# First-batch row scaling shared between ScalarE and VectorE, and a single wide reciprocal in the closing block

A Trainium2 kernel in raw Bass, reviewed for correctness before it was run.

## The reference

~~~python
import numpy as np
import jax
import jax.numpy as jnp
def _softmax(x, axis=-1):
    return jax.nn.softmax(x, axis=axis)
def _gelu(x):
    return jax.nn.gelu(x, approximate=True)
def _silu(x):
    return jax.nn.silu(x)
def _sigmoid(x):
    return jax.nn.sigmoid(x)
def _layernorm(x, axis=-1, eps=1e-5):
    m = jnp.mean(x, axis=axis, keepdims=True)
    v = jnp.var(x, axis=axis, keepdims=True)
    return (x - m) / jnp.sqrt(v + eps)
def _scatter_add(tgt, idx, src, axis=0):
    return tgt.at[idx].add(src)
def _segment_sum(src, seg, n):
    return jax.ops.segment_sum(src, seg, n)
kernel_name = 'mk_conv_seq_d1_conv_nchw64_aabca4'
def setup_inputs(seed: int = 0):
    np.random.seed(seed)
    _w = jnp.asarray
    def _rec_inputs():
        import jax
        import jax.numpy as jnp
        _gk = jax.random.key(seed)
        x = -0.0009438 + 1 * jax.random.normal(jax.random.fold_in(_gk, 1), (2, 64, 96, 96), jnp.float32)
        return x
    x = _rec_inputs()
    def _L0_conv_setup():
        import jax, jax.numpy as jnp
        import numpy as np
        from jax import lax
        EPS = 1e-05
        def group_norm1(x, g, b):
            mu = jnp.mean(x, axis=(1, 2, 3), keepdims=True)
            var = jnp.var(x, axis=(1, 2, 3), keepdims=True)
            xn = (x - mu) * lax.rsqrt(var + EPS)
            return xn * g[None, :, None, None] + b[None, :, None, None]
        def dwconv(x, w, b):
            C = x.shape[1]
            k = w.shape[-1]
            p = k // 2
            out = lax.conv_general_dilated(x, w, (1, 1), [(p, p), (p, p)], dimension_numbers=('NCHW', 'OIHW', 'NCHW'), feature_group_count=C)
            return out + b[None, :, None, None]
        def conv1x1(x, w, b):
            return jnp.einsum('oc,bchw->bohw', w, x) + b[None, :, None, None]
        key = jax.random.key(seed)
        ks = jax.random.split(key, 10)
        B, C, H, W = (2, 64, 96, 96)
        s = 0.05
        return {'x': jax.random.normal(ks[0], (B, C, H, W), jnp.float32), 'n1_g': jnp.ones((C,), jnp.float32), 'n1_b': jnp.zeros((C,), jnp.float32), 'w3': jax.random.normal(ks[1], (C, 1, 3, 3), jnp.float32) * s, 'b3': jnp.zeros((C,), jnp.float32), 'w5': jax.random.normal(ks[2], (C, 1, 5, 5), jnp.float32) * s, 'b5': jnp.zeros((C,), jnp.float32), 'w7': jax.random.normal(ks[3], (C, 1, 7, 7), jnp.float32) * s, 'b7': jnp.zeros((C,), jnp.float32), 'gate_w': jax.random.normal(ks[4], (C, C), jnp.float32) * s, 'gate_b': jnp.zeros((C,), jnp.float32), 'proj_w': jax.random.normal(ks[5], (C, C), jnp.float32) * s, 'proj_b': jnp.zeros((C,), jnp.float32), 'n2_g': jnp.ones((C,), jnp.float32), 'n2_b': jnp.zeros((C,), jnp.float32), 'q_w': jax.random.normal(ks[6], (C, C), jnp.float32) * s, 'q_b': jnp.zeros((C,), jnp.float32), 'k_w': jax.random.normal(ks[7], (C, C), jnp.float32) * s, 'k_b': jnp.zeros((C,), jnp.float32), 'v_w': jax.random.normal(ks[8], (C, C), jnp.float32) * s, 'v_b': jnp.zeros((C,), jnp.float32)}
    _L0_conv_all = _L0_conv_setup()
    _L0_conv_in = {k: v for k, v in _L0_conv_all.items() if k in ('n1_g', 'n1_b', 'w3', 'b3', 'w5', 'b5', 'w7', 'b7', 'gate_w', 'gate_b', 'proj_w', 'proj_b', 'n2_g', 'n2_b', 'q_w', 'q_b', 'k_w', 'k_b', 'v_w', 'v_b', )}
    del _L0_conv_all
    return {
        "x": x,
        "L0_conv_n1_g": _L0_conv_in["n1_g"],
        "L0_conv_n1_b": _L0_conv_in["n1_b"],
        "L0_conv_w3": _L0_conv_in["w3"],
        "L0_conv_b3": _L0_conv_in["b3"],
        "L0_conv_w5": _L0_conv_in["w5"],
        "L0_conv_b5": _L0_conv_in["b5"],
        "L0_conv_w7": _L0_conv_in["w7"],
        "L0_conv_b7": _L0_conv_in["b7"],
        "L0_conv_gate_w": _L0_conv_in["gate_w"],
        "L0_conv_gate_b": _L0_conv_in["gate_b"],
        "L0_conv_proj_w": _L0_conv_in["proj_w"],
        "L0_conv_proj_b": _L0_conv_in["proj_b"],
        "L0_conv_n2_g": _L0_conv_in["n2_g"],
        "L0_conv_n2_b": _L0_conv_in["n2_b"],
        "L0_conv_q_w": _L0_conv_in["q_w"],
        "L0_conv_q_b": _L0_conv_in["q_b"],
        "L0_conv_k_w": _L0_conv_in["k_w"],
        "L0_conv_k_b": _L0_conv_in["k_b"],
        "L0_conv_v_w": _L0_conv_in["v_w"],
        "L0_conv_v_b": _L0_conv_in["v_b"],
    }
def reference(x, L0_conv_n1_g, L0_conv_n1_b, L0_conv_w3, L0_conv_b3, L0_conv_w5, L0_conv_b5, L0_conv_w7, L0_conv_b7, L0_conv_gate_w, L0_conv_gate_b, L0_conv_proj_w, L0_conv_proj_b, L0_conv_n2_g, L0_conv_n2_b, L0_conv_q_w, L0_conv_q_b, L0_conv_k_w, L0_conv_k_b, L0_conv_v_w, L0_conv_v_b):
    import jax
    import jax.numpy as jnp
    def _L0_conv_ref(x, n1_g, n1_b, w3, b3, w5, b5, w7, b7, gate_w, gate_b, proj_w, proj_b, n2_g, n2_b, q_w, q_b, k_w, k_b, v_w, v_b):
        import jax, jax.numpy as jnp
        import numpy as np
        from jax import lax
        EPS = 1e-05
        def group_norm1(x, g, b):
            mu = jnp.mean(x, axis=(1, 2, 3), keepdims=True)
            var = jnp.var(x, axis=(1, 2, 3), keepdims=True)
            xn = (x - mu) * lax.rsqrt(var + EPS)
            return xn * g[None, :, None, None] + b[None, :, None, None]
        def dwconv(x, w, b):
            C = x.shape[1]
            k = w.shape[-1]
            p = k // 2
            out = lax.conv_general_dilated(x, w, (1, 1), [(p, p), (p, p)], dimension_numbers=('NCHW', 'OIHW', 'NCHW'), feature_group_count=C)
            return out + b[None, :, None, None]
        def conv1x1(x, w, b):
            return jnp.einsum('oc,bchw->bohw', w, x) + b[None, :, None, None]
        B, C, H, W = x.shape
        h = group_norm1(x, n1_g, n1_b)
        f = dwconv(h, w3, b3) + dwconv(h, w5, b5) + dwconv(h, w7, b7)
        g = jax.nn.sigmoid(conv1x1(f, gate_w, gate_b))
        x = x + conv1x1(f * g, proj_w, proj_b)
        h = group_norm1(x, n2_g, n2_b)
        N = H * W
        q = conv1x1(h, q_w, q_b).reshape(B, C, N).transpose(0, 2, 1)
        k = conv1x1(h, k_w, k_b).reshape(B, C, N)
        v = conv1x1(h, v_w, v_b).reshape(B, C, N).transpose(0, 2, 1)
        scale = C ** (-0.5)
        attn = jax.nn.softmax(jnp.einsum('bnc,bcm->bnm', q, k) * scale, axis=-1)
        out = jnp.einsum('bnm,bmc->bnc', attn, v)
        out = out.transpose(0, 2, 1).reshape(B, C, H, W)
        return x + out
    def _gn(v, G=32, eps=1e-5):
        B_, C_, H_, W_ = v.shape
        g = v.reshape(B_, G, C_ // G, H_, W_)
        m = jnp.mean(g, axis=(2, 3, 4), keepdims=True)
        s = jnp.var(g, axis=(2, 3, 4), keepdims=True)
        return ((g - m) / jnp.sqrt(s + eps)).reshape(v.shape)
    def _ln_c(v, eps=1e-6):
        m = jnp.mean(v, axis=1, keepdims=True)
        s = jnp.var(v, axis=1, keepdims=True)
        return (v - m) / jnp.sqrt(s + eps)
    def _ln_t(v, eps=1e-5):
        m = jnp.mean(v, axis=-1, keepdims=True)
        s = jnp.var(v, axis=-1, keepdims=True)
        return (v - m) / jnp.sqrt(s + eps)
    def _to_tokens(v):
        B_, C_, H_, W_ = v.shape
        return v.reshape(B_, C_, H_ * W_).transpose(0, 2, 1)
    def _from_tokens(t, like):
        B_, C_, H_, W_ = like.shape
        return t.transpose(0, 2, 1).reshape(B_, C_, H_, W_)
    x = _L0_conv_ref(x, L0_conv_n1_g, L0_conv_n1_b, L0_conv_w3, L0_conv_b3, L0_conv_w5, L0_conv_b5, L0_conv_w7, L0_conv_b7, L0_conv_gate_w, L0_conv_gate_b, L0_conv_proj_w, L0_conv_proj_b, L0_conv_n2_g, L0_conv_n2_b, L0_conv_q_w, L0_conv_q_b, L0_conv_k_w, L0_conv_k_b, L0_conv_v_w, L0_conv_v_b)
    return x
_drawn_inputs = setup_inputs
def setup_inputs(seed=0):
    import zlib
    import numpy as np
    out = dict(_drawn_inputs(seed))
    spreads = {'L0_conv_n1_g': (1.0, 0.6),
     'L0_conv_n1_b': (0.0, 0.8),
     'L0_conv_b3': (0.0, 0.365),
     'L0_conv_b5': (0.0, 0.359),
     'L0_conv_b7': (0.0, 0.417),
     'L0_conv_gate_b': (0.0, 0.8),
     'L0_conv_proj_b': (0.0, 0.1),
     'L0_conv_n2_g': (1.0, 0.6),
     'L0_conv_n2_b': (0.0, 0.1),
     'L0_conv_q_b': (0.0, 0.8),
     'L0_conv_k_b': (0.0, 0.8),
     'L0_conv_v_b': (0.0, 0.1)}
    factors = {'L0_conv_gate_w': 6.101, 'L0_conv_q_w': 5.974, 'L0_conv_k_w': 5.855}
    for name, (base, spread) in spreads.items():
        noise = np.random.default_rng([zlib.crc32(name.encode()), seed]).standard_normal(out[name].shape)
        drawn = base * np.exp(spread * noise) if base else spread * noise
        out[name] = jnp.asarray(drawn.astype(out[name].dtype))
    for name, factor in factors.items():
        out[name] = (out[name] * factor).astype(out[name].dtype)
    return out
~~~

## The kernel before

This version passed the check below.

Parts that the change does not touch are left out, as marked.

~~~python
from contextlib import ExitStack
import numpy as np
import concourse.bass as bass
from concourse import mybir
F32 = mybir.dt.float32
F16 = mybir.dt.float16
ALU = mybir.AluOpType
ACT = mybir.ActivationFunctionType
AX = mybir.AxisListType
RMAX = bass.bass_isa.ReduceOp.max
B, C, H, W = 2, 64, 96, 96
P = 128
N = H * W
HR = H // 2
NHALF = HR * W
EPS = 1e-5
CH = 512
HCH = CH // 2
NCH = NHALF // CH
NBLK = N // CH
NPAIR = N // (2 * P)
NQT = CH // P
NVIS = NQT * NCH
GP = 4
NG = NPAIR // GP
NSLOT = 8
H_ACT, H_DVE = 2, 3
KW = 7
PAD = KW // 2
WINDOWS, GRP = 4, 32
WROWS = H // WINDOWS
WIN = WROWS + 2 * PAD
BIAS_ROW = WIN
XW = W + 2 * PAD
GROUPS, COLS = 4, 4
NK = C // GROUPS
NSET = NK // COLS
WN = WINDOWS * W
TAP_COLS = NK * KW
BAND_ROWS = 4
BAND_GROUPS = WROWS // BAND_ROWS
K_ROWS = KW + 1
AHEAD = 4
ROW_SUMS = 6
RECS = 8
SEEDED = (0, 1)
QK_TOP = 2.0 ** 14
ROUNDING = 1.0 + 2.0 ** -10
ONE = 2.0 ** 14
M_ROW = 1.0 / (ONE * 64)
def program(nc, x, x_rows, conv_w, per_row, per_channel, matrices, matrices_t, out):
    with ExitStack() as ctx:
        def sb(name, shape, dt=F32):
            return ctx.enter_context(nc.sbuf_tensor(name, shape, dt))
        def sem(name):
            return ctx.enter_context(nc.semaphore(name))
        def flat(t):
            return t.rearrange("p a b -> p (a b)")
        f_dram = nc.dram_tensor("f_scratch", (B, C, N), F32, kind="Internal").ap()
# ... lines 60 to 69 left out
        WG, WP, WV, WQ, WK = range(5)
# ... lines 71 to 75 left out
        N_XR, N_BANDS = B * NK * WINDOWS * XW, TAP_COLS * WROWS
        N_E, N_Q = NSLOT * 2 * CH, NHALF
        arena = sb("arena", [P, N_E + 2 * N_Q + NHALF])
        xr = arena[:, 0:N_XR].rearrange("p (b k w x) -> p b k w x", b=B, k=NK, w=WINDOWS)
        bands = arena[:, N_XR:N_XR + N_BANDS].rearrange("p (m r) -> p m r", r=WROWS)
        E = arena[:, 0:N_E].rearrange("p (s t c) -> p s t c", s=NSLOT, t=2)
        QQ = arena[:, N_E:N_E + N_Q].bitcast(F16).rearrange("p (h n) -> p h n", h=2)
        KK = arena[:, N_E + N_Q:N_E + 2 * N_Q].bitcast(F16).rearrange("p (h n) -> p h n", h=2)
# ... lines 84 to 86 left out
        N_QS = 2 * 3 * CH // 2
        QS = arena2[:, 0:N_QS].bitcast(F16).rearrange("p (s k c) -> p s k c", s=2, k=3)
        accA = arena2[:, N_QS:N_QS + 2 * CH].rearrange("p (s c) -> p s c", s=2)
        accB = arena2[:, N_QS + 2 * CH:N_QS + 3 * CH]
        N_SHIFT, N_W = WROWS * GRP, GROUPS * TAP_COLS
# ... lines 92 to 100 left out
        var = sb("var", [P, 3])
        aff1 = sb("aff1", [P, B, 2, NK])
        aff = sb("aff", [P, 2])
        spread = sb("spread", [P, 2])
        reach = sb("reach", [P, 2])
        mean_abs = sb("mean_abs", [P, 1])
        grec = sb("grec", [P, 1])
        bnd = sb("bnd", [P, 10])
        one16 = sb("one16", [P, P], F16)
        QM = sb("QM", [P, 2, CH], F16)
        mseed = sb("mseed", [P, 2, CH])
        mxp = sb("mxp", [P, NQT, NCH])
        m4 = sb("m4", [P, NQT])
        negm = sb("negm", [P, NQT, P], F16)
        accS = sb("accS", [P, CH])
        pva = sb("pva", [P, HCH])
        pvb = sb("pvb", [P, HCH])
        pvt = sb("pvt", [P, HCH])
        rsum = sb("rsum", [P, HCH])
        rec = sb("rec", [P, HCH])
        xst = sb("xst", [P, 2, HCH])
        ot = sb("ot", [P, 2, HCH])
        V = vals[:].rearrange("p (t h c) -> p t h c", h=2, c=C)
        T = E[:, 0:2, :, :].rearrange("p a b c -> p (a b) c")
        gs = E[:, 2:4, :, :].rearrange("p a b c -> p (a b) c")
        QH, QL, KH, KL = QQ[:, 0, :], QQ[:, 1, :], KK[:, 0, :], KK[:, 1, :]
        ps = ctx.enter_context(nc.psum_tensor("ps", [P, 8, CH], F32))
        S_BANK, MX_BANK, ACC_BANK, SUM_BANK = 0, 4, 6, 7
        GS_PAIRS = 4
        STAT_BANK = 3
        STAT1_BANK = (7, 3)
        PROJ_BANK = 2
        prm_in = sem("prm_in")
        mat_in = sem("mat_in")
        x_ready = sem("x_ready")
        xr_in = [[sem(f"xr_in{b}{q}") for q in range(NSET)] for b in range(B)]
        cw_in = sem("cw_in")
        f_in = sem("f_in")
        f_out = [sem("f_out0"), sem("f_out1")]
        shifts_ready = sem("shifts_ready")
        rowp_in = sem("rowp_in")
        rows_scaled = sem("rows_scaled")
        wsum_ready = sem("wsum_ready")
        core_ready = sem("core_ready")
        bands_ps = sem("bands_ps")
        bands_out = sem("bands_out")
        bn1_done = sem("bn1_done")
        xr_ready = sem("xr_ready")
        conv_ps = sem("conv_ps")
        conv_out = sem("conv_out")
        const_ready = sem("const_ready")
        pool_step = sem("pool_step")
        dve_step = sem("dve_step")
        nat_in = sem("nat_in")
        wmax_ready = sem("wmax_ready")
        wstat_ready = sem("wstat_ready")
        bn_done = sem("bn_done")
        m4_done = sem("m4_done")
        norm_done = sem("norm_done")
# ... lines 160 to 162 left out
        root_ready = sem("root_ready")
        aff_ready = sem("aff_ready")
        gate_ready = sem("gate_ready")
        sig_ready = sem("sig_ready")
# ... lines 167 to 198 left out
        rs_copied = sem("rs_copied")
        rec_ready = sem("rec_ready")
        pv_summed = sem("pv_summed")
        acc_free = sem("acc_free")
# ... lines 203 to 205 left out
        QK_CHUNKS = [(0, 0)] + [(1, c) for c in range(NCH)] + [(0, c) for c in range(1, NCH)]
        ITEMS = QK_CHUNKS + [(2, g) for g in range(NCH)]
        LOOK = 3
        LATE = 2
        ITEM_BANK = (2, 3, 6)
        FIRST_MX = (0, 4)
# ... lines 212 to 214 left out
        BESIDE = 2 * NSET - 2
# ... lines 216 to 223 left out
        SEEDS = sum(is_seeded(SEEDED[0], p) for p in range(NPAIR))
# ... lines 225 to 230 left out
        def _(sp):
# ... lines 232 to 234 left out
            def load_rows(b):
                for q in range(NSET):
                    at = slice(COLS * q, COLS * q + COLS)
                    sp.dma_start(xr[:, b, at, :, :], x_rows[b, :, at, :, :]).then_inc(xr_in[b][q], 16)
            def put_convolved(b, q):
                s = NSET * b + q
# ... lines 241 to 258 left out
            for h in (0, 1):
                at = slice(C * h, C * h + C)
                sp.dma_start(wT[at, :, at], matrices_t[:, :, :]).then_inc(mat_in, 16)
                sp.dma_start(wnat[at, :, at], matrices[:, :, :]).then_inc(nat_in, 16)
            load_x(0)
            sp.wait_ge(bands_ps, BAND_GROUPS)
# ... lines 265 to 272 left out
            for q in range(NSET - 1):
                put_convolved(1, q)
            def stage_queries(at, half):
                for part, of in ((0, QH), (1, QL)):
                    for h in (0, 1):
                        sp.dma_start(QS[C * h:C * h + C, half, part, :], of[C * half:C * half + C, bass.ds(at, CH)]
                                     ).then_inc(qs_in[half], 16)
            def stage_max_queries(at, half):
                for h in (0, 1):
                    sp.dma_start(QM[C * h:C * h + C, half, :], QH[C * half:C * half + C, bass.ds(at, CH)]
                                 ).then_inc(qm_in[half], 16)
            def first_queries(b):
# ... lines 285 to 290 left out
                stage_queries(0, 0)
            def pixels(at, half, h):
                return bass.ds(at + half * NHALF + h * HCH, HCH)
            def attend(b, i, par, store, queries=True, max_queries=True):
# ... lines 295 to 310 left out
                if store:
                    store_out(b, i - 1, before, par)
            def store_out(b, i, at, par):
                sp.wait_ge(o_ready, blk(b, 2 * i + par) + 2)
                for h in (0, 1):
# ... lines 316 to 341 left out
        def _(pool):
# ... lines 343 to 366 left out
            for k in range(NSET):
                for e, w in enumerate((0, WINDOWS - 1)):
                    pool.wait_ge(rows_scaled, NK + COLS * (k + 1))
                    at = xr[:, 1, COLS * k:COLS * k + COLS, w, PAD:PAD + W]
                    nc.gpsimd.tensor_tensor(at, at, edges[:, e:e + 1].unsqueeze(2).to_broadcast([P, COLS, W]), ALU.mult
                                            ).then_inc(xr_ready, 1)
            def add_a(n, p):
                e = E[:, slot_of(n % 2, p), 0, :]
                pool.wait_ge(e_ready, NPAIR * n + p + 2)
                pool.wait_ge(adda_free, NSLOT + NPAIR * n + p)
                nc.gpsimd.tensor_tensor(accA[:, n % 2, :], accA[:, n % 2, :], e, ALU.add).then_inc(adda_free, 1)
            def first_a(n):
                pool.wait_ge(e_ready, NPAIR * n + 3)
                nc.gpsimd.tensor_tensor(accA[:, n % 2, :], E[:, slot_of(n % 2, 0), 0, :], E[:, slot_of(n % 2, 1), 0, :],
                                        ALU.add).then_inc(adda_free, 2)
            def total(n):
                pool.wait_ge(adda_free, NSLOT + NPAIR * (n + 1))
                pool.wait_ge(accb_out, n + 1)
                if n:
                    pool.wait_ge(rs_ready, n)
                nc.gpsimd.tensor_tensor(accS[:], accA[:, n % 2, :], accB[:], ALU.add).then_inc(sum_ready, 1)
            def fill_source(n):
                pool.wait_ge(m_ready, n + 1)
                nc.gpsimd.tensor_scalar(mseed[:, n % 2, :], QS[:, n % 2, 2, :], ONE * C, None, ALU.mult).then_inc(mseed_ready, 1)
            def attend(b, j):
                n = blk(b, j)
# ... lines 393 to 396 left out
                for p in range(2, NPAIR):
                    add_a(n, p)
                    if j and p == 12:
                        pool.wait_ge(acc_free, 4 * n)
                        if n > 1:
                            pool.wait_ge(o_ready, n)
                        nc.gpsimd.tensor_tensor(pvt[:], pva[:], pvb[:], ALU.add).then_inc(pv_summed, 1)
                    if j and p == 28:
                        pool.wait_ge(rec_ready, RECS * n)
                        pool.wait_ge(pv_summed, n)
                        nc.gpsimd.tensor_tensor(pvt[:], pvt[:], rec[:], ALU.mult).then_inc(norm_done, 1)
            for b in range(B):
                for c in range(NCH):
                    pool.wait_ge(sig_ready, NCH * b + c + 1)
                    at = f[:, c * CH:(c + 1) * CH]
                    nc.gpsimd.tensor_tensor(at, at, gs[:, c % 3, :], ALU.mult).then_inc(fg_ready, 1)
                pool.wait_ge(spread_ready, b + 1)
                nc.gpsimd.partition_all_reduce(reach[:], spread[:], P, RMAX).then_inc(reach_ready, 1)
                for c, (which, chunk) in enumerate(QK_CHUNKS):
                    n = 2 * NCH * b + c
                    cols = slice(chunk * CH, (chunk + 1) * CH)
                    hi, lo = ((QH, QL), (KH, KL))[which]
                    pool.wait_ge(t_ready, n + 1)
# ... lines 420 to 425 left out
        def _(act):
            act.sem_inc(e_ready, 1)
            def exponentials(n, p):
# ... lines 429 to 434 left out
                nc.scalar.activation(flat(E[:, slot_of(n % 2, p), :, :]),
                                     flat(ps[:, S_BANK + 2 * buf:S_BANK + 2 * buf + 2, :]),
                                     ACT.Exp, scale=bnd[:, 6:7]).then_inc(e_ready, 1)
            def move_pv(n, parts=((0, 0), (0, 1), (1, 0), (1, 1))):
                act.wait_ge(pv_free, NSLOT + NPAIR * (n + 1))
                if n:
                    act.wait_ge(pv_summed, n)
                for k, h in parts:
                    nc.scalar.activation((pva, pvb)[k][C * h:C * h + C, :],
                                         ps[C * k:C * k + C, ACC_BANK, h * HCH:(h + 1) * HCH], ACT.Copy).then_inc(acc_free, 1)
            def copy_row_sums(n, bank):
                act.wait_ge(rs_ready, n + 1)
                if n:
                    act.wait_ge(rec_ready, RECS * n)
                nc.scalar.activation(rsum[:], ps[:, bank, 0:HCH], ACT.Copy).then_inc(rs_copied, 1)
            def widen_maxima(n):
                act.wait_ge(m4_done, n + 1)
# ... lines 452 to 471 left out
                        seed(b, j, p + 2)
                    if p == 1 and j:
                        move_pv(n - 1, ((0, 0), (0, 1)))
                        act.wait_ge(acc_free, 4 * n - 1)
                        move_pv(n - 1, ((1, 0),))
                    if p == NPAIR - 3 and j + 1 < NBLK:
                        widen_maxima(n + 1)
                    if p == NPAIR - 1 and j + 1 < NBLK:
                        place_maxima(n + 1)
            def root(n):
                act.wait_ge(var_ready, n + 1)
                nc.scalar.activation(var[:, 1:2], var[:, 0:1], ACT.Sqrt).then_inc(root_ready, 1)
            def scale_rows(b, k):
                at = xr[:, b, k, :, PAD:PAD + W]
                nc.scalar.activation(at, at, ACT.Identity, bias=aff1[:, b, 1, k:k + 1], scale=aff1[:, b, 0, k:k + 1]
                                     ).then_inc(rows_scaled, 1)
            def take_bands(i):
                act.wait_ge(bands_ps, i + 1)
                nc.scalar.activation(bands[:, :, BAND_ROWS * i:BAND_ROWS * i + BAND_ROWS].rearrange("p m r -> p r m"),
                                     ps[:, i, 0:BAND_ROWS * TAP_COLS].rearrange("p (r m) -> p r m", r=BAND_ROWS), ACT.Copy
                                     ).then_inc(bands_out, 1)
            for i in range(BAND_GROUPS):
                take_bands(i)
            for b in range(B):
                root(b)
                act.wait_ge(aff_ready, b + 1)
                for k in range(NK):
                    scale_rows(b, k)
            for b in range(B):
                if b:
                    act.wait_ge(adda_free, NSLOT + pair0(b, 0) - GS_PAIRS)
                    act.wait_ge(addb_free, NSLOT + pair0(b, 0) - GS_PAIRS)
                for c in range(NCH):
                    n = NCH * b + c
                    act.wait_ge(gate_ready, n + 1)
                    if c >= 3:
                        act.wait_ge(fg_ready, n - 2)
                    nc.scalar.activation(gs[:, c % 3, :], ps[:, c % 2, :], ACT.Sigmoid,
                                         bias=prm[:, GB:GB + 1]).then_inc(sig_ready, 1)
                    if b and c in (1, 2):
                        move_pv(blk(b, 0) - 1, ((c - 1, 0), (c - 1, 1)))
                    if b and c == 3:
                        copy_row_sums(blk(b, 0) - 1, MX_BANK + 1)
                if b == 0:
                    act.wait_ge(conv_ps, BESIDE + 1)
                    act.wait_ge(f_out[BESIDE % 2], 16 * COLS * (BESIDE // 2))
                    nc.scalar.activation(evac[:, BESIDE % 2, :, :], ps[:, 4:8, 0:WN], ACT.Copy).then_inc(conv_out, 1)
                act.wait_ge(x1_spread, b + 1)
                nc.scalar.activation(spread[:, 1:2], spread[:, 1:2], ACT.Sqrt).then_inc(spread_ready, 1)
                root(B + b)
                act.wait_ge(aff_ready, B + b + 1)
                for c in range(H_ACT):
                    nc.scalar.activation(f[:, c * CH:(c + 1) * CH], x1[:, c * CH:(c + 1) * CH], ACT.Identity, bias=aff[:, 1:2],
                                         scale=aff[:, 0:1]).then_inc(h_act, 1)
                act.wait_ge(scale_ready, b + 1)
# ... lines 527 to 550 left out
        def _(dve):
# ... lines 552 to 559 left out
            def row_masks():
                chain(nc.vector.tensor_reduce(fold[:], ident[:].rearrange("p (g i) -> p i g", g=GROUPS), AX.X, ALU.add))
                nc.vector.tensor_reduce(edges[:, 0:1], fold[:, 0:PAD], AX.X, ALU.add)
                nc.vector.tensor_reduce(edges[:, 1:2], fold[:, WROWS + PAD:WIN], AX.X, ALU.add)
                chain(nc.vector.tensor_reduce(edges[:, 2:3], fold[:, PAD:PAD + WROWS], AX.X, ALU.add))
                chain(nc.vector.tensor_scalar(edges[:, 0:2], edges[:, 0:2], -1.0, 1.0, ALU.mult, ALU.add))
                nc.vector.tensor_scalar(core[:], ones[:], edges[:, 2:3], None, ALU.mult).then_inc(core_ready, 1)
            def joint_kernel():
                dve.wait_ge(cw_in, 16)
                r = slice(0, K_ROWS)
                chain(nc.vector.tensor_tensor(wsum[r, :], wraw[r, 0, :], wraw[r, 1, :], ALU.add))
                nc.vector.tensor_tensor(wsum[r, :], wsum[r, :], wraw[r, 2, :], ALU.add).then_inc(wsum_ready, 1)
            def weight_norms():
                dve.wait_ge(nat_in, 32)
                dve.wait_ge(prm_in, 16)
                for k in (0, 1):
                    nc.vector.tensor_reduce(wstat[:, k:k + 1], wnat[:, k, :], AX.X, ALU.add,
                                            apply_absolute_value=True)
                    nc.vector.tensor_reduce(wstat[:, 2 + k:3 + k], prm[:, QB + k:QB + k + 1], AX.X, ALU.max,
# ... lines 579 to 582 left out
            def moments(n, share, gamma=None):
                bank = STAT1_BANK[n] if n < B else STAT_BANK
                dve.wait_ge(st_ps, 2 * n + 1)
                chain(nc.vector.tensor_scalar(tot[:], ps[:, bank, 0:2], share, None, ALU.mult))
                chain(nc.vector.tensor_tensor(dev[:, 0:1], mv[:, 0:1], tot[:, 0:1], ALU.subtract))
                nc.vector.tensor_tensor(dev[:, 1:2], dev[:, 0:1], dev[:, 0:1], ALU.mult).then_inc(st_in, 1)
                nc.vector.tensor_reduce(mean_abs[:], tot[:, 0:1], AX.X, ALU.max, apply_absolute_value=True)
                chain(nc.vector.tensor_scalar(tot[:, 0:1], tot[:, 0:1], -1.0, None, ALU.mult))
                dve.wait_ge(st_ps, 2 * n + 2)
                chain(nc.vector.scalar_tensor_tensor(out=tot[:, 1:2], in0=ps[:, bank, 2:3], scalar=share,
                                                     in1=tot[:, 1:2], op0=ALU.mult, op1=ALU.add))
                nc.vector.tensor_scalar(var[:, 0:1], tot[:, 1:2], EPS, None, ALU.add).then_inc(var_ready, 1)
                dve.wait_ge(root_ready, n + 1)
                chain(nc.vector.reciprocal(tot[:, 1:2], var[:, 1:2]))
                if gamma is not None:
                    nc.vector.tensor_tensor(grec[:], prm[:, gamma:gamma + 1], tot[:, 1:2], ALU.mult)
                chain(nc.vector.scalar_tensor_tensor(out=var[:, 2:3], in0=var[:, 0:1], scalar=tot[:, 1:2], in1=tot[:, 1:2],
                                                     op0=ALU.mult, op1=ALU.mult))
                chain(nc.vector.tensor_scalar(var[:, 2:3], var[:, 2:3], -0.5, 1.5, ALU.mult, ALU.add))
                if gamma is not None:
                    nc.vector.tensor_tensor(aff[:, 0:1], grec[:], var[:, 2:3], ALU.mult)
                chain(nc.vector.tensor_tensor(tot[:, 1:2], tot[:, 1:2], var[:, 2:3], ALU.mult))
            def norm(n, gamma, beta):
                moments(n, 1.0 / P, gamma)
                nc.vector.scalar_tensor_tensor(out=aff[:, 1:2], in0=aff[:, 0:1], scalar=tot[:, 0:1], in1=prm[:, beta:beta + 1],
                                               op0=ALU.mult, op1=ALU.add).then_inc(aff_ready, 1)
            def row_stats(b):
                for k in range(NK):
                    if k % COLS == 0:
                        dve.wait_ge(xr_in[b][k // COLS], 16)
                    nc.vector.bn_stats(bn1[:, k, :], xr[:, b, k, :, PAD:PAD + W]).then_inc(bn1_done, 1)
                dve.wait_ge(bn1_done, NK * (b + 1))
                nc.vector.bn_aggr(mv[:], flat(bn1[:])).then_inc(st_in, 1)
            def row_norm(b):
                dve.wait_ge(rowp_in, 16)
                moments(b, 1.0 / H)
                chain(nc.vector.tensor_scalar(aff1[:, b, 0, :], rowp[:, 0, :], tot[:, 1:2], None, ALU.mult))
                nc.vector.scalar_tensor_tensor(out=aff1[:, b, 1, :], in0=aff1[:, b, 0, :], scalar=tot[:, 0:1],
                                               in1=rowp[:, 1, :], op0=ALU.mult, op1=ALU.add).then_inc(aff_ready, 1)
            def mask_rows(k):
                dve.wait_ge(rows_scaled, COLS * (k + 1))
                for e, w in enumerate((0, WINDOWS - 1)):
                    at = xr[:, 0, COLS * k:COLS * k + COLS, w, PAD:PAD + W]
                    nc.vector.tensor_scalar(at, at, edges[:, e:e + 1], None, ALU.mult).then_inc(xr_ready, 1)
            def take_convolved(s):
                dve.wait_ge(conv_ps, s + 1)
                if s >= 2:
                    dve.wait_ge(f_out[s % 2], 16 * COLS * (s // 2))
                nc.vector.tensor_copy(evac[:, s % 2, :, :], ps[:, conv_bank(s):conv_bank(s) + 4, 0:WN]).then_inc(conv_out, 1)
            def reduce_max(m, v, bank=MX_BANK):
                if v == 0 and m:
                    dve.wait_ge(m4_done, m // NVIS)
                dve.wait_ge(mx_ready, m + 1)
                nc.vector.reduce_max(flat(mxp[:])[:, v:v + 1], flat(ps[:, bank:bank + 2, :]), AX.X).then_inc(mx_free, 1)
            def maxima(n):
                dve.wait_ge(mx_free, 1 + NVIS * (n + 1))
                if n:
                    dve.wait_ge(nm_ready, n)
                nc.vector.reduce_max(m4[:], mxp[:], AX.X).then_inc(m4_done, 1)
            def add_b(n, p):
                e = E[:, slot_of(n % 2, p), 1, :]
                dve.wait_ge(e_ready, NPAIR * n + p + 2)
                if p == 1:
                    nc.vector.tensor_tensor(ps[:, SUM_BANK, :], E[:, slot_of(n % 2, 0), 1, :], e, ALU.add).then_inc(addb_free, 2)
                else:
                    dve.wait_ge(addb_free, NSLOT + NPAIR * n + p)
                    nc.vector.tensor_tensor(ps[:, SUM_BANK, :], ps[:, SUM_BANK, :], e, ALU.add).then_inc(addb_free, 1)
            def sums_out(n):
                dve.wait_ge(addb_free, NSLOT + NPAIR * (n + 1))
                if n:
                    dve.wait_ge(sum_ready, n)
                nc.vector.tensor_copy(accB[:], ps[:, SUM_BANK, :]).then_inc(accb_out, 1)
                dve.wait_ge(accb_out, n + 1)
            def reciprocals(n, k):
                dve.wait_ge(rs_copied, n + 1)
                if n:
                    dve.wait_ge(norm_done, n)
                at = slice(k * HCH // RECS, (k + 1) * HCH // RECS)
                nc.vector.reciprocal(rec[:, at], rsum[:, at]).then_inc(rec_ready, 1)
            def move_last_pv(n):
                dve.wait_ge(pv_free, NSLOT + NPAIR * (n + 1))
                if n:
                    dve.wait_ge(pv_summed, n)
                nc.vector.tensor_copy(pvb[C:P, :], ps[C:P, ACC_BANK, HCH:CH]).then_inc(acc_free, 1)
            def sum_pv(n):
                dve.wait_ge(acc_free, 4 * (n + 1))
                dve.wait_ge(o_ready, n + 1)
                nc.vector.tensor_tensor(pvt[:], pva[:], pvb[:], ALU.add).then_inc(pv_summed, 1)
            def normalize(n):
                dve.wait_ge(rec_ready, RECS * (n + 1))
                dve.wait_ge(pv_summed, n + 1)
                nc.vector.tensor_tensor(pvt[:], pvt[:], rec[:], ALU.mult).then_inc(norm_done, 1)
            def write_out(b, j):
                n = blk(b, j)
                done = (b * (NBLK // 2) + j // 2) * 32
                dve.wait_ge(norm_done, n + 1)
                dve.wait_ge(xst_ready[j % 2], done + 32)
                dve.wait_ge(o_stored[j % 2], done + 32)
                nc.vector.scalar_tensor_tensor(out=ot[:, j % 2, :], in0=pvt[:], scalar=prm[:, VB:VB + 1],
                                               in1=xst[:, j % 2, :], op0=ALU.add, op1=ALU.add).then_inc(o_ready, 1)
            def attend(b, j):
                n = blk(b, j)
                if j:
                    move_last_pv(n - 1)
                for p in range(NPAIR):
                    if p < NPAIR - AHEAD:
                        if j + 1 < NBLK:
                            if j:
                                reduce_max(NVIS * (n + 1) + AHEAD + p, AHEAD + p)
                            else:
                                v = p + p // 8
                                reduce_max(NVIS * (n + 1) + v, v)
                    elif j + 2 < NBLK:
                        v = p - (NPAIR - AHEAD)
                        reduce_max(NVIS * (n + 2) + v, v)
                    if p + 1 < NPAIR:
                        add_b(n, p + 1)
                    if j == 0 and p < NPAIR - AHEAD and p % 8 == 7:
                        reduce_max(NVIS * (n + 1) + p + p // 8 + 1, p + p // 8 + 1)
                    if p == NPAIR - AHEAD - 1 and j + 1 < NBLK:
                        maxima(n + 1)
                    if j:
                        if 11 <= p < 11 + 2 * RECS and p % 2:
                            reciprocals(n - 1, (p - 11) // 2)
                        if p == 32:
                            write_out(b, j - 1)
                sums_out(n)
            joint_kernel()
            dve.wait_ge(const_ready, 4)
            row_masks()
            row_stats(0)
            row_norm(0)
            for k in range(NSET):
                mask_rows(k)
            row_stats(1)
            take_convolved(0)
            row_norm(1)
            nc.vector.tensor_copy(ident16[:], ident[:]).then_inc(const_ready, 1)
            weight_norms()
            for s in range(1, BESIDE):
                take_convolved(s)
            for b in range(B):
                def x1_stats(c):
                    dve.wait_ge(x1_ready, NCH * b + c + 1)
                    at = x1[:, c * CH:(c + 1) * CH]
                    nc.vector.bn_stats(bn[:, c, :], at).then_inc(bn_done, 1)
                for c in range(NCH):
                    n = NCH * b + c
                    dve.wait_ge(proj_ready, n + 1)
                    if c == 0:
                        dve.wait_ge(x_ready, 32 * (b + 1))
                    at = x1[:, c * CH:(c + 1) * CH]
                    nc.vector.scalar_tensor_tensor(out=at, in0=ps[:, PROJ_BANK + c % 2, :], scalar=prm[:, PB:PB + 1],
                                                   in1=xs[:, c * CH:(c + 1) * CH], op0=ALU.add,
                                                   op1=ALU.add).then_inc(x1_ready, 1)
                    if c:
                        x1_stats(c - 1)
                    if b and c in (4, 5):
                        for k in range(RECS // 2 * (c - 4), RECS // 2 * (c - 3)):
                            reciprocals(blk(b, 0) - 1, k)
                    if b and c == 6:
                        sum_pv(blk(b, 0) - 1)
# ... lines 745 to 753 left out
                def normalize_x1(first, last):
                    at = slice(first * CH, last * CH)
                    nc.vector.tensor_scalar(f[:, at], x1[:, at], aff[:, 0:1], aff[:, 1:2], ALU.mult, ALU.add).then_inc(h_dve, 1)
                dve.wait_ge(aff_ready, B + b + 1)
                normalize_x1(H_ACT, H_ACT + H_DVE)
                dve.wait_ge(reach_ready, b + 1)
                dve.wait_ge(wmax_ready, 1)
                chain(nc.vector.scalar_tensor_tensor(out=bnd[:, 0:1], in0=reach[:, 0:1], scalar=mean_abs[:], in1=reach[:, 1:2],
                                                     op0=ALU.add, op1=ALU.add))
                chain(nc.vector.scalar_tensor_tensor(out=bnd[:, 0:1], in0=bnd[:, 0:1], scalar=tot[:, 1:2], in1=wmax[:, 4:5],
                                                     op0=ALU.mult, op1=ALU.mult))
                chain(nc.vector.tensor_tensor(bnd[:, 1:2], bnd[:, 0:1], wmax[:, 5:6], ALU.add))
                chain(nc.vector.scalar_tensor_tensor(out=bnd[:, 2:4], in0=wmax[:, 0:2], scalar=bnd[:, 1:2],
                                                     in1=wmax[:, 2:4], op0=ALU.mult, op1=ALU.add))
                chain(nc.vector.tensor_scalar(bnd[:, 2:4], bnd[:, 2:4], 1e-12, ROUNDING / QK_TOP, ALU.max, ALU.mult))
                chain(nc.vector.reciprocal(bnd[:, 4:6], bnd[:, 2:4]))
                nc.vector.tensor_tensor(bnd[:, 7:9], bnd[:, 4:6], prm[:, QB:QB + 2], ALU.mult).then_inc(scale_ready, 1)
                chain(nc.vector.tensor_tensor(bnd[:, 6:7], bnd[:, 2:3], bnd[:, 3:4], ALU.mult))
                chain(nc.vector.tensor_scalar(bnd[:, 6:7], bnd[:, 6:7], C ** -0.5, None, ALU.mult))
                if b == 0:
                    take_convolved(BESIDE + 1)
                normalize_x1(H_ACT + H_DVE, NCH)
                for c in range(NVIS):
                    kc, qt = divmod(c, NQT)
                    reduce_max(NVIS * blk(b, 0) + c, NCH * qt + kc, FIRST_MX[c % 2])
                maxima(blk(b, 0))
                for j in range(NBLK):
                    attend(b, j)
            n = blk(B - 1, NBLK - 1)
            for k in range(RECS):
                reciprocals(n, k)
            sum_pv(n)
            normalize(n)
            write_out(B - 1, NBLK - 1)
        @block.tensor
        def _(pe):
            pe.sem_inc(pv_free, NSLOT)
            def stats(n, of, bank=STAT_BANK, between=None):
                pe.wait_ge(st_in, n + 1)
                nc.tensor.matmul(ps[:, bank, 0:2], of[:], mv[:], start=True, stop=True).then_inc(st_ps, 1)
                if between is not None:
                    between()
                pe.wait_ge(st_in, n + 2)
                nc.tensor.matmul(ps[:, bank, 2:3], of[:], dev[:, 1:2], start=True, stop=True).then_inc(st_ps, 1)
            def scores(par, p, peers, seeds=None):
                if peers is not None:
                    pe.wait_ge(e_ready, peers + 1)
                keys = slice(p * P, (p + 1) * P)
                terms = ((KH[:, keys], 0), (KL[:, keys], 0), (KH[:, keys], 1), (one16[:], 2))
                if seeds is not None:
                    pe.wait_ge(seeded, seeds)
                    terms = terms[:3]
                for k, (of, part) in enumerate(terms):
                    for t in (0, 1):
                        rows = slice(C * t, C * t + C)
                        a = nc.tensor.matmul(ps[:, S_BANK + 2 * (p % 2) + t, :], of[rows], QS[rows, par, part, :],
                                             start=(k == 0 and seeds is None), stop=(k == len(terms) - 1),
                                             skip_group_check=True)
                a.then_inc(s_ready, 1)
            def weigh(par, p, n):
# ... lines 814 to 818 left out
            def max_scores(half, qt, kc, m, bank=MX_BANK):
                for t in (0, 1):
                    rows = slice(C * t, C * t + C)
                    a = nc.tensor.matmul(ps[:, bank + t, :], QM[rows, half, qt * P:(qt + 1) * P],
                                         KH[rows, kc * CH:(kc + 1) * CH], start=True, stop=True)
# ... lines 824 to 831 left out
            def row_sums(n, bank):
                pe.wait_ge(sum_ready, n + 1)
                for h in (0, 1):
                    a = nc.tensor.matmul(ps[C * h:C * h + C, bank, 0:HCH], ones[:, 0:C],
                                         accS[:, h * HCH:(h + 1) * HCH], start=True, stop=True)
                a.then_inc(rs_ready, 1)
            def attend(b, i, par, first=False, looks=2):
# ... lines 839 to 854 left out
                for p in range(0, NPAIR, 2):
# ... lines 856 to 860 left out
                    if p + 2 < NPAIR:
                        if p == ROW_SUMS + 2 and not first:
                            pe.wait_ge(rs_copied, n)
                        scores(par, p + 2, n0 + p + 1)
# ... lines 865 to 870 left out
                    visit(p + 1)
                    if p == 0 and not first:
                        pe.wait_ge(acc_free, 4 * n)
                    weigh(par, p, n0 + p)
# ... lines 875 to 1009 left out
def kernel(**inputs):
# ... lines 1011 to 1015 left out
    columns = [np.tile(raw[n], 2)[:, None] for n in both]
# ... lines 1017 to 1042 left out
    for name, a in given.items():
        arrays[f"in_{name}"] = a = np.ascontiguousarray(a)
        args.append(nc.dram_tensor(f"in_{name}", a.shape, mybir.dt.from_np(a.dtype), kind="ExternalInput").ap())
    out = nc.dram_tensor("out", (B, C, N), F32, kind="ExternalOutput").ap()
# ... lines 1047 to 1050 left out
~~~

## The change

The first batch's group-norm rows were all scaled by ScalarE while VectorE waited to mask them. VectorE now scales rows 2 and 3 itself, as soon as `aff1` is ready, and counts them on the same `rows_scaled` semaphore, so the first convolution can start sooner. At the end of the kernel, the eight reciprocal slices become one instruction that adds `RECS` to `rec_ready`. That instruction is placed after `sum_pv`, which shortens the serial tail.

~~~diff
--- before.py
+++ after.py
@@ -128,8 +128,9 @@
         S_BANK, MX_BANK, ACC_BANK, SUM_BANK = 0, 4, 6, 7
         GS_PAIRS = 4
         STAT_BANK = 3
         STAT1_BANK = (7, 3)
+        DVE_SCALES = (2, 3)
         PROJ_BANK = 2
         prm_in = sem("prm_in")
         mat_in = sem("mat_in")
         x_ready = sem("x_ready")
@@ -495,9 +496,10 @@
             for b in range(B):
                 root(b)
                 act.wait_ge(aff_ready, b + 1)
                 for k in range(NK):
-                    scale_rows(b, k)
+                    if b or k not in DVE_SCALES:
+                        scale_rows(b, k)
             for b in range(B):
                 if b:
                     act.wait_ge(adda_free, NSLOT + pair0(b, 0) - GS_PAIRS)
                     act.wait_ge(addb_free, NSLOT + pair0(b, 0) - GS_PAIRS)
@@ -652,14 +654,14 @@
                 if n:
                     dve.wait_ge(sum_ready, n)
                 nc.vector.tensor_copy(accB[:], ps[:, SUM_BANK, :]).then_inc(accb_out, 1)
                 dve.wait_ge(accb_out, n + 1)
-            def reciprocals(n, k):
+            def reciprocals(n, k, parts=1):
                 dve.wait_ge(rs_copied, n + 1)
                 if n:
                     dve.wait_ge(norm_done, n)
-                at = slice(k * HCH // RECS, (k + 1) * HCH // RECS)
-                nc.vector.reciprocal(rec[:, at], rsum[:, at]).then_inc(rec_ready, 1)
+                at = slice(k * HCH // RECS, (k + parts) * HCH // RECS)
+                nc.vector.reciprocal(rec[:, at], rsum[:, at]).then_inc(rec_ready, parts)
             def move_last_pv(n):
                 dve.wait_ge(pv_free, NSLOT + NPAIR * (n + 1))
                 if n:
                     dve.wait_ge(pv_summed, n)
@@ -711,8 +713,13 @@
             dve.wait_ge(const_ready, 4)
             row_masks()
             row_stats(0)
             row_norm(0)
+            dve.wait_ge(aff_ready, 1)
+            for k in DVE_SCALES:
+                at = xr[:, 0, k, :, PAD:PAD + W]
+                nc.vector.tensor_scalar(at, at, aff1[:, 0, 0, k:k + 1], aff1[:, 0, 1, k:k + 1], ALU.mult, ALU.add
+                                        ).then_inc(rows_scaled, 1)
             for k in range(NSET):
                 mask_rows(k)
             row_stats(1)
             take_convolved(0)
@@ -779,11 +786,10 @@
                 maxima(blk(b, 0))
                 for j in range(NBLK):
                     attend(b, j)
             n = blk(B - 1, NBLK - 1)
-            for k in range(RECS):
-                reciprocals(n, k)
             sum_pv(n)
+            reciprocals(n, 0, RECS)
             normalize(n)
             write_out(B - 1, NBLK - 1)
         @block.tensor
         def _(pe):
~~~

## The check

The check is the build for the chip, then a run in the instruction-level simulator with its race detector on. The run must end, and the outputs must be finite and agree with the reference within bounds. The ways it can end:

A. it passes
B. a data race: two accesses to the same memory (SBUF, PSUM or DRAM) that nothing orders, a PSUM bank conflict among them
C. a semaphore race: a wait that different increments can meet, or an increment or clear that is not ordered with a wait and can change what the wait sees
D. deadlock or hang: instructions wait on each other for ever, whether the build finds the cycle, the simulator stops, or the run times out
E. NaN or inf turns up in an output or on the way
F. wrong values: finite, but they differ from the reference by more than the check allows
G. a read of memory that was never written or still holds another tile's data, or an access out of bounds
H. the build refuses the kernel: no space, an operand or instruction that the hardware rules do not allow, or a check of the builder such as low-precision accumulation
I. the chip stops the program with an error

## The review, before the run

Constants: `NK` = 16, `COLS` = 4, `NSET` = 4, `RECS` = 8, `HCH` = 256.

**`rows_scaled`, the riskiest place.** Before the change only ScalarE incremented it, so each value named one prefix of rows. Now ScalarE adds 14 for batch 0, in the order 0, 1, 4, 5, ..., 15. VectorE adds 2, for rows 2 and 3. Both engines start after `aff_ready` reaches 1, and nothing orders one stream against the other.

The reader is `dve.wait_ge(rows_scaled, COLS * (k + 1))` in `mask_rows`, for 4, 8, 12 and 16. The value 4 is meant to be rows 0 and 1 from ScalarE plus 2 and 3 from VectorE. It can equally be ScalarE's 0, 1, 4 and 5, or 0, 1, 4 and row 2. The values 8 and 12 are loose in the same way. Only 16 needs every increment.

The defence is that VectorE issues its two scalings before it reaches the wait. That is issue order, not completion. The Trainium skill's VectorE page says that the drain does not make a same-engine read after write safe. The kernel follows that rule: dependent small operations go through `chain(...)`, and `row_norm` is followed by `dve.wait_ge(aff_ready, 1)` on VectorE's own increment.

If ScalarE's four increments meet the wait, `mask_rows(0)` may read rows 2 and 3 of `xr` in place while their scaling is in flight. No other wait closes this: there is no `chain` on the new `tensor_scalar`, and no private semaphore like the `h_act`/`h_dve` pair.

Likely timing hides it. A row has 4 × 96 = 384 elements, about 0.5 µs on ScalarE by the cycle table. The two VectorE instructions need about 0.5 µs together if the two-port mode engages. ScalarE's fourth increment comes near 2 µs, so the values should be right. A detector that asks which increments can meet a wait should still object.

**Later waits on `rows_scaled`.** The pool engine's `NK + COLS * (k + 1)` starts at 20. ScalarE's batch 1 rows follow `aff_ready` 2, which VectorE posts after `mask_rows(3)` has waited for 16. These are unique. The total is still 32, so no count is missing.

**Other mixed semaphores.** `acc_free` at `4 * n - 1` and `4 * n` requires every increment possible by then. The pool engine's `xr_ready` increments come after VectorE's, through `aff_ready`. Neither has the new ambiguity.

**`aff1` and `xr` operands.** `aff1[:, 0, 0, k:k + 1]` is a [P, 1] fp32 pointer scalar, and so is the bias. Writing `aff1[:, 0, 0, :]` is chained; `aff1[:, 0, 1, :]` carries `aff_ready`. The view `xr[:, 0, k, :, PAD:PAD + W]` is [128, 4, 96] on both sides, exactly in place. ScalarE's rows are disjoint from rows 2 and 3. The earlier `bn_stats` reads are closed by `bn1_done`.

**Tail reciprocals.** `slice(0, 256)` covers all of `rec`. The increment of 8 brings `rec_ready` to `RECS * (n + 1)`, as `normalize` expects. Increments above 1 on compute are already used, as in `.then_inc(adda_free, 2)`. The reuse of `rec` is held by `norm_done` ≥ n. Calls with `parts=1` are unchanged.

**Tail order.** `sum_pv` now precedes the reciprocal. It waits on `acc_free` and `o_ready`. Of the counts that the tail raises, the shown ScalarE helpers `move_pv` and `copy_row_sums` wait only on `pv_summed` n and `rec_ready` `RECS * n`, both from earlier blocks. No cycle appears.

**PSUM, numerics, space.** No PSUM access is added. Multiply then add in fp32 matches the Identity activation within rounding. No new tile is allocated.

The place deserving the least trust is the shared `rows_scaled` counter at the waits for 4, 8 and 12. A separate semaphore for VectorE's two rows, waited on before `mask_rows(0)`, with ScalarE's thresholds lowered to 2, 6, 10 and 14, would remove the doubt. The pool engine's thresholds would drop by 2 as well.

Chances: A 0.25, B 0.09, C 0.60, D 0.02, E 0.01, F 0.01, G 0.01, H 0.01, I 0.00.

Forecast: C.

## The result

The version failed with a semaphore race.

~~~text
SemaphoreRace: DVE (I-14127) waits for semaphore $117 rows_scaled >= 4, which can be met by DVE (I-14124) (incremented it to 1), DVE (I-14125) (incremented it to 2), Activation (I-4892) (incremented it to 3), Activation (I-4893) (incremented it to 4) and also by Activation (I-4892) (incremented it to 3), Activation (I-4893) (incremented it to 4), Activation (I-4894) (incremented it to 5), Activation (I-4895) (incremented it to 6), Activation (I-4896) (incremented it to 7), Activation (I-4897) (incremented it to 8), Activation (I-4898) (incremented it to 9), Activation (I-4899) (incremented it to 10), Activation (I-4900) (incremented it to 11), Activation (I-4901) (incremented it to 12), Activation (I-4902) (incremented it to 13), Activation (I-4903) (incremented it to 14), Activation (I-4904) (incremented it to 15), Activation (I-4905) (incremented it to 16): on hardware the wait may pass after either.
~~~

## Why

The fault is that two engines add to one counter without any order between them, and a wait below the full total then reads it. The new VectorE loop runs over `for k in DVE_SCALES:` and ends each `tensor_scalar` with `).then_inc(rows_scaled, 1)`. ScalarE still adds to the same semaphore in `scale_rows`, now under `if b or k not in DVE_SCALES:`. Both engines are released by the first `aff_ready` increment and run freely after it.

The first reader is `dve.wait_ge(rows_scaled, COLS * (k + 1))` in `mask_rows`, which is a wait for 4 when `k` is 0. The message matches the arithmetic:

- I-14124 and I-14125 on VectorE are the two added scalings, the only VectorE instructions shown that count on `rows_scaled`.
- I-4892 to I-4905 are fourteen ScalarE increments, which is `NK` minus two for batch 0.

In the recorded order VectorE took the count to 1 and 2, and ScalarE then took it from 3 to 16. The intended way to reach 4 is two increments from each engine. The tool's second way uses ScalarE increments only, since fourteen are available and four suffice. VectorE having issued its two scalings earlier does not count as their completion.

What the wait fails to guarantee can be narrowed. VectorE gives at most two increments, so a count of 4 always includes at least two from ScalarE, which are rows 0 and 1. Likewise 8, 12 and 16 include at least 6, 10 and 14, enough for the rows of those trips. Only rows 2 and 3 are exposed, at the first wait: `mask_rows(0)` multiplies their edge windows in place while nothing proves that their scaling has finished.

Before the change ScalarE was the only producer. Its increments come in program order, so 4 could mean only rows 0 to 3.

No repair is shown. One that the code shown supports, not run, gives VectorE's two rows their own count:

- Create a new semaphore, for example `rows_scaled_dve`, and increment that one in the added loop.
- Wait for 2 on it before the `mask_rows` loop.
- Lower the `mask_rows` wait to `COLS * (k + 1) - len(DVE_SCALES)`, giving 2, 6, 10 and 14.
- Lower the pool engine's `NK + COLS * (k + 1)` by 2 as well, since the total falls from 32 to 30.

Each semaphore then has one producer, and the wait for 2 really orders the masking after the scaling. That cures the gap rather than hiding it from the check. Any reader of `rows_scaled` in lines left out would need the same adjustment.

The other edits do not appear in the message. They are the `parts` argument of `reciprocals`, the increment by `parts` on `rec_ready`, and the move of `sum_pv` ahead of the reciprocal. The line `dve.wait_ge(aff_ready, 1)` orders the coefficients before their use and is not part of the fault.

The evidence does not settle whether the waits for 8 and 12 would also be reported, whether the tail edits pass, or whether the output of this run was numerically right.

## On a chip

It could do harm: if ScalarE's first four increments arrived before VectorE's scaling of rows 2 and 3 had landed, the masking could read stale values, and the Trainium skill's VectorE page says that the pipeline drain does not make a same-engine read after write safe. The order in the message has both VectorE increments before ScalarE's first, so on that timing rows 2 and 3 would be scaled before the masking reads them; no chip run is shown.

## The review in hindsight

The review named the fault and chose the right letter. The deciding step was to list which increments could make up the value: "It can equally be ScalarE's 0, 1, 4 and 5, or 0, 1, 4 and row 2." It then refused the tempting defence with "That is issue order, not completion", and it did not let a favourable timing estimate stand in for an order. The tool's second alternative is that ScalarE-only case.

One sentence could have gone further: "The values 8 and 12 are loose in the same way." That is true of the counter, but the data are not exposed in the same way. With at most two VectorE increments, 8 and 12 still force at least six and ten ScalarE rows, which cover the rows that those trips mask. Subtracting the other engine's maximum from each threshold shows that only rows 2 and 3, at the wait for 4, are at risk.

## What to carry to other kernels

When part of a loop's work moves to another engine, check every wait on the semaphore that the loop counts on. If two unordered producers share it and each adds 1 at a time, any threshold below the sum of what both can have added by that wait can be met by a different mix than the one intended. Off TensorE, a compute instruction issued earlier on the waiting engine itself (VectorE here) is not thereby complete, so it has to be covered by an unambiguous wait or an explicit drain. Give each producer its own semaphore and recompute every threshold, those of later readers included.
